# A change to a kernel

A Trainium2 kernel in raw Bass. Each change is traced through the code before it is run; then its result is given, and at the end why.

## The inputs

From the reference program:

~~~python
kernel_name = 'mk_decoder_preln_d1_seqx_r4_db1b48'
~~~

The reference program's inputs, by name, type and shape:

~~~text
x: float32 [4, 1024, 256]
ctx_1024: float32 [4, 77, 256]
L0_attn_Wq: float32 [256, 256]
L0_attn_Wk: float32 [256, 256]
L0_attn_Wv: float32 [256, 256]
L0_attn_Wo: float32 [256, 256]
L0_ffn_W_exp: float32 [256, 1024]
L0_ffn_b_exp: float32 [1024]
L0_ffn_up_weights: float32 [10, 512, 2, 2]
L0_ffn_up_bias: float32 [1024]
L0_ffn_down_weights: float32 [10, 512, 2, 2]
L0_ffn_W_con: float32 [1024, 256]
L0_ffn_b_con: float32 [256]
L0_ffn_down_bias: float32 [256]
~~~

## The kernel

This version passes the check below. Parts that the changes do not touch are left out, as marked.

~~~python
from contextlib import ExitStack
import concourse.bass as bass
from concourse import mybir
F32 = mybir.dt.float32
BF16 = mybir.dt.bfloat16
ALU = mybir.AluOpType
ACT = mybir.ActivationFunctionType
AX = mybir.AxisListType
P = 128
B, L, D = 4, 1024, 256
NH, HD = 16, 16
S = 77
HID = 1024
KD = D // P
TT = L // P
HALF = 512
HT = HID // P
NG = 4
GH = NH // NG
LEAD, LAST, AHEAD, SOON = 6, 8, 5, 4
# ... lines 21 to 24 left out
LN_EPS, Z_EPS = 1e-5, 1e-5
UPPER, LOWER = 39, 38
W_BLK, CB, EDGE = 26, 40, 8
# ... lines 28 to 30 left out
SPAN = 64 + UPPER
BIG = 1e30
N_STAGE, LOW = 10, 7
DC = D + 1
CH, GRP, RING, HOLD = 8, 8, 16, 32
PAIR, WAYS, LANES = 2, 2, 128
# ... lines 37 to 40 left out
def norm_units(kind, b, gap=0):
    pause, all_tiles = [("pause",)] * gap, (kind, b, 0, TT)
    return ([("stats", kind, b, i) for i in range(TT // 2)] + [("variance",) + all_tiles] + pause + [("root",) + all_tiles] + pause
            + [("rstd",) + all_tiles] + [("normal", kind, b, i) for i in range(TT // 2)])
# ... lines 45 to 47 left out
    return (add + [("stats", kind, b, i), ("stats", kind, b, j), ("variance",) + tiles, ("root",) + tiles, ("rstd",) + tiles,
                   ("normal", kind, b, i), ("normal", kind, b, j), (turn, b, i), (turn, b, j)] + end)
def half_parts(kind, turn, b, first):
    def part(h):
        tiles = (kind, b, TT // 2 * h, TT // 2 * (h + 1))
        i, j = 2 * h, 2 * h + 1
        return ([("stats", kind, b, i), ("stats", kind, b, j), ("variance",) + tiles, ("root",) + tiles],
                [("rstd",) + tiles, ("normal", kind, b, i), ("normal", kind, b, j), (turn, b, i), (turn, b, j)])
    return part(first), part(1 - first)
def whole_norm(kind, turn, b):
    tiles, pairs = (kind, b, 0, TT), range(TT // 2)
    return ([("stats", kind, b, i) for i in pairs] + [("variance",) + tiles, ("root",) + tiles],
            [("rstd",) + tiles] + [("normal", kind, b, i) for i in pairs] + [(turn, b, i) for i in range(4)])
def half_norms(kind, turn, b, adds, first=0):
    (s0, n0), (s1, n1) = half_parts(kind, turn, b, first)
    a0, a1 = adds[2 * first:2 * first + 2], adds[2 - 2 * first:4 - 2 * first]
    return a0 + s0 + a1 + n0 + s1 + n1
def woven(parts, fill, weight=None):
# ... lines 66 to 72 left out
def balanced(parts, rows, pe_time, dve_time):
# ... lines 74 to 77 left out
    for n, units in enumerate(parts):
        units = list(units)
        spent, passed = spent + dve[n], passed + pe[n]
        while left and (spent + dve_time(left[0]) / 2 <= total * passed / sum(pe) or n == len(parts) - 1):
            spent += dve_time(left[0])
            units.append(left.pop(0))
# ... lines 84 to 91 stand in the diff
def spread(steps, fill, due=()):
    due = dict(due)
    fill = in_halves(fill)
    size = lambda u: SIZE[u[1]] / 2 if u[0] == "half" else SIZE[u[0]] / (2 if u[0] in HALVED else 1)
    total, done, out = sum(size(u) for u in fill), 0, []
    left = list(fill)
    for n, units in enumerate(steps):
        units = list(units)
        must = max([k + 1 for k, u in enumerate(left) if due.get(u, len(steps)) <= n], default=0)
        while left and (must > 0 or done + size(left[0]) / 2 <= total * (n + 1) / len(steps) or n == len(steps) - 1):
            done += size(left[0])
            units.append(left.pop(0))
            must -= 1
        out.append(units)
    return out
def flat(parts):
    return [u for units in parts for u in units]
def make_plan():
    ns = len(attention_steps())
    turns = lambda b: [("turn_x", b, i) for i in range(4)]
    front = lambda b, gap=2: norm_units("x", b, gap) + turns(b) + [("qk", b, i) for i in range(8)]
    values = lambda b: [("value", b, i) for i in range(TT // 2)]
    both = lambda b: [("scores", b, 0, a) for a in range(2)]
    wo = lambda b: [("wo", b, i) for i in range(TT // 2)]
# ... lines 116 to 124 left out
    along = lambda b: [("along", b, i) for i in range(TT // 2)]
    ready = lambda b: along(b) + norm_units("ffn", b) + [("turn_f", b, i) for i in range(4)] + [("base", b)]
    quick_ready = lambda b, first: half_norms("ffn", "turn_f", b, along(b), first) + [("base", b)]
    chain = lambda u: [("chain", u, k, 0) for k in range(1, LOW)] + [("chain", u, LOW - 1, 1)]
    pairs = lambda u, st: [("mix", u, st, r) for r in range(HT // 2)]
    up = [("up", m) for m in range(HT)]
# ... lines 131 to 136 left out
    qc = L // HALF
    whole, short = ns // NG, ns // NG // (qc + 1)
    value_due = lambda b: {("value", b, i): (2 * i if i < 2 else short + 2 * i) for i in range(TT // 2)}
    wo_due = lambda b: {("wo", b, i): whole + short - 1 if i < 2 else 2 * whole - 1 for i in range(TT // 2)}
    context, order = [("context", i) for i in range(B)], [("order", i) for i in range(B)]
    w1 = [("w1", i) for i in range(4)]
# ... lines 143 to 166 stand in the diff
    def matrix_time(u):
        if u[0] == "scores":
            return 4.4 * width(u[2]) / HALF
        if u[0] == "products":
            return 10.5 * width(u[2]) / HALF
        return SIZE.get(u[1] if u[0] == "half" else u[0], 0) / (2 if u[0] == "half" or u[0] in HALVED else 1)
    def vector_time(u):
        if u[0] == "products":
            g, tokens, kt = pairs_of[u[2]]
# ... lines 176 to 197 stand in the diff
    (s0, n0), (s1, n1) = half_parts("ffn", "turn_f", 2, 1)
    a = along(2)
    plan += outs(1, 1)[:1] + a[2:] + s0 + a[:2] + outs(1, 1)[1:] + n0[:-2] + s1 + n0[-2:]
    plan += hidden(2, 1)[:SOON] + n1 + [("base", 2)] + hidden(2, 1)[SOON:]
    plan += flat(woven(singles(hidden(2, 0)), ready(3))) + outs(2, 1) + outs(2, 0)
    plan += hidden(3, 0) + hidden(3, 1) + outs(3, 0) + outs(3, 1)
    plan = flat([u, ("gelu",) + u[1:]] if u[0] == "hidden" and u not in early_hidden else [u] for u in plan)
# ... lines 205 to 207 left out
def layer(nc, x, ctx_in, Wq, Wk, Wv, Wo, W_exp, b_exp, up_w, up_b, down_w, W_con, b_con, down_b, out):
    steps = attention_steps()
# ... lines 210 to 212 left out
    NO = len(last_of)
# ... lines 214 to 217 left out
    plan = make_plan()
    item_of = {u: k for k, u in enumerate(u for u in plan if u[0] in ITEM_KINDS)}
    normals = [u for u in plan if u[0] == "normal"]
    normal_of = {u[1:]: k for k, u in enumerate(normals)}
# ... lines 222 to 233 left out
    def later(what, b):
        return 1 if what == "ffn" and b < PAIR else 0
# ... lines 236 to 240 left out
    def bank(*unit):
        return item_of[unit] % 2
    qk_dram = nc.dram_tensor("qk_parts", (B, 2, PARTS, D, L), BF16, kind="Internal").ap()
    dist_dram = nc.dram_tensor("dist", (B // PAIR, WAYS, PAIR, 32 * T * CB), F32, kind="Internal").ap()
# ... lines 245 to 252 left out
    def rows_of(way):
        return slice(64 * way, 64 * way + UPPER)
    with ExitStack() as ctx:
        def sb(name, shape, dt=F32):
            return ctx.enter_context(nc.sbuf_tensor(name, shape, dt))
        def sem(name):
            return ctx.enter_context(nc.semaphore(name))
        X = sb("X", [P, B, TT, D])
        CTX = sb("CTX", [SPAN, B, D])
# ... lines 262 to 268 stand in the diff
        ZT = sb("ZT", [P, HALF // 32])
        MIXA = sb("MIXA", [P, 8, DC])
        FOLD = sb("FOLD", [P, 8 * DC + HT * P + 2 * LOW * 2 * HT + 2 * 4 * 3 * 4 + 2 * HT])
        W2E = sb("W2E", [P, HT, DC])
        MORE = sb("MORE", [P, 2 * CH * CB + GRP * CB // 2])
        STATS = [sb("STATS", [P, TT, 6]), sb("STATS2", [P, TT, 6])]
        MV = [sb("MV", [P, TT, 2]), sb("MV2", [P, TT, 2])]
# ... lines 276 to 281 stand in the diff
        PLACE = sb("PLACE", [LANES, CB + 1])
        FIRST = sb("FIRST", [LANES, CB + 1], BF16)
        XX = sb("XX", [P, TT * D + KD * L])
        XN = XX[:, 0:TT * D].rearrange("p (t d) -> p t d", t=TT)
        XNT = XX[:, TT * D:TT * D + KD * L].rearrange("p (k t) -> p k t", k=KD)
        ARENA = sb("ARENA", [P, ARENA_WORDS])
        at = [0]
        def view(words, dt=F32, of=None):
            of = ARENA if of is None else of
            a = of[:, at[0]:at[0] + words]
            at[0] += words
            assert at[0] <= of.shape[1], at[0]
            return a if dt == F32 else a.bitcast(dt)
# ... lines 295 to 304 left out
        REACH = view(RING * (CB + 1) // 2, BF16, FOLD)[0:LANES].rearrange("p (t c) -> p t c", t=RING)
        TWO = view(RING * CB // 2, BF16, FOLD)[0:LANES].rearrange("p (t c) -> p t c", t=RING)
# ... lines 307 to 318 left out
        LANE = view(32, of=MORE)[0:LANES]
        ALLOF = view(32, of=MORE)[0:LANES]
        ONE = view(2, of=MORE)[0:LANES]
        at[0] = 0
# ... lines 323 to 330 stand in the diff
        at[0] = parts_end
        R1 = view(HALF)
        WQKV = view(KD * 3 * D).rearrange("p (k n) -> p k n", k=KD)
        before_path = at[0] - HALF - KD * 3 * D
        SPARE = view(PAIR * (W_BLK * CB - L))
# ... lines 336 to 353 left out
        XB = view(TT * D).rearrange("p (t d) -> p t d", t=TT)
# ... lines 355 to 366 left out
        psW = ctx.enter_context(nc.psum_tensor("psW", [P, 2, HALF], F32))
        s_const = sem("s_const")
        s_w_in = sem("s_w_in")
        s_wo_in = sem("s_wo_in")
        s_ones = sem("s_ones")
        s_ctx_in = sem("s_ctx_in")
# ... lines 373 to 378 stand in the diff
        s_var = sem("s_var")
        s_sd = sem("s_sd")
        s_xn = sem("s_xn")
        s_part1 = sem("s_part1")
# ... lines 383 to 385 left out
        s_qk = sem("s_qk")
        s_sq = sem("s_sq")
        s_mask = sem("s_mask")
        s_av = sem("s_av")
# ... lines 390 to 395 stand in the diff
        s_kind = sem("s_kind")
        s_lanes = sem("s_lanes")
        s_upto = sem("s_upto")
        s_mark = sem("s_mark")
# ... lines 400 to 405 left out
        s_path_out = [[sem(f"s_path_out{w}_{i}") for i in range(2)] for w in range(B // PAIR)]
        s_pt_in = [[sem(f"s_pt_in{b}_{h}") for h in range(2)] for b in range(B)]
# ... lines 408 to 411 left out
        s_base = sem("s_base")
        s_bias = sem("s_bias")
# ... lines 414 to 434 left out
                (1, 9): (W1R, W2E), (1, 8): (W2E, W1R), (1, 7): (W1R, W2E)}
        mix_of = {u[1:]: k for k, u in enumerate(u for u in plan if u[0] == "mix" or (u[0] == "up" and u[1] % 2))}
        def mixed(u, st, r):
            return mix_of[(2 * r + 1,) if (u, st) == (0, LOW) else (u, st, r)] + 1
# ... lines 439 to 445 stand in the diff
                sp.dma_start(W2E.rearrange("p m d -> p (m d)")[u * LOW * HT:(u + 1) * LOW * HT, 0:256],
                             w[0:LOW].rearrange("s (m q) o i -> (s m) (q o i)", m=HT)).then_inc(s_coef_in, 16)
                sp.dma_start(W2E.rearrange("p m d -> p (m d)")[12 * u:12 * (u + 1), 256:768],
                             w[LOW:N_STAGE].rearrange("s (r p) o i -> (s r) (p o i)", p=P)).then_inc(s_coef_in, 16)
                sp.dma_start(ROWB[HT * u:HT * (u + 1)], (b_exp, up_b)[u].rearrange("(m p) -> m p", p=P)).then_inc(s_coef_in, 16)
            sp.dma_start(WE.rearrange("p u j q -> p (u j q)")[:, 0:KD * HID].rearrange("p (k h) -> p k h", k=KD),
                         W_exp.rearrange("(k p) h -> p k h", p=P)).then_inc(s_we_in, 16)
            sp.dma_start(BIAS[:], b_con.rearrange("(a n) -> a n", a=1).to_broadcast([P, D])).then_inc(s_bias_in, 16)
            sp.dma_start(BIAS2, down_b.rearrange("(a n) -> a n", a=1).to_broadcast([P, D])).then_inc(s_bias_in, 16)
            def later_inputs():
                sp.dma_start(CTX[0:S], ctx_in.rearrange("b s d -> s b d")).then_inc(s_ctx_in, 16)
# ... lines 457 to 460 left out
                sp.wait_ge(s_const, N_CONST)
                sp.dma_start(dist_dram.rearrange("w y i (p n) -> p (w y i) n", p=P),
                             ZERO.unsqueeze(1).to_broadcast([P, B * WAYS, FILL])).then_inc(s_zero, 16)
            def parts_out(b, m):
                for i in range(2):
                    sp.wait_ge(s_split, b * 8 + 4 * m + 2 * i + 2)
                    dst = qk_dram[b, i].rearrange("c (m p) t -> m p c t", m=2)[m]
                    sp.dma_start(dst, QP[:, m, i]).then_inc(s_parts_out, 16)
                sp.wait_ge(s_parts_out, b * 64 + 32 * (m + 1))
            def stack_in(b, g):
                if b * NG + g >= 2:
                    sp.wait_ge(s_qk, (b * NG + g - 1) * 2 * NS // NG)
                for slot in range(len(Q_PART)):
                    rows = slice(slot, STACK, len(Q_PART))
                    for i, (dst, part) in enumerate(((QST, Q_PART), (KST, K_PART))):
                        src = qk_dram[b, i, part[slot]].rearrange("(g j d) t -> g d j t", g=NG, j=GH)[g]
                        sp.dma_start(dst[rows, g % 2], src).then_inc(s_stack[g % 2], 16)
            def dist_out(b, h):
                sp.wait_ge(s_edge, b // PAIR + 1)
                if b == 0 and h == 0:
                    sp.wait_ge(s_zero, 16)
                for n, way in enumerate((h, 1 - h)):
# ... lines 483 to 489 stand in the diff
                for lanes, marks in ((slice(0, 64), MARK), (slice(64, 128), TURNED)):
                    sp.dma_start(by_lane(path_dram, w)[lanes, g * GRP:(g + 1) * GRP], marks[lanes, n % 2]).then_inc(s_path_out[w][n % 2], 16)
            def path_in(b, late):
                if b < PAIR:
                    sp.wait_ge(s_ready, ready("value", B - 1, TT // 2 - 1))
                    sp.wait_ge(s_split, 8 * B)
                else:
                    sp.wait_ge(s_ready, ready("along", b - PAIR, TT // 2 - 1))
                groups = T // GRP - (0 if late else early // GRP)
                for i in range(2):
                    sp.wait_ge(s_path_out[b // PAIR][i], 16 * WAYS * ((groups + 1 - i) // 2))
                for way, marks in enumerate((by_row(path_dram, b, 0), by_row_mirrored(path_dram, b))):
                    turn = early if way == 0 else W_BLK - early
                    blocks = slice(0, turn) if late != way else slice(turn, W_BLK)
                    sp.dma_start(PT[rows_of(way), b % PAIR].rearrange("p (w c) -> p w c", c=CB)[:, blocks], marks[:, blocks]
                                 ).then_inc(s_pt_in[b][late], 16)
            def distances(w, k):
                if k < 2:
                    for i in range(PAIR):
                        for h in range(2):
                            sp.wait_ge(s_dist_out[PAIR * w + i][h][h if k == 0 else 1 - h], 16)
                    if w and k == 0:
                        for j in range(2):
                            sp.wait_ge(s_path_out[0][j], 16 * WAYS * ((T // GRP + 1 - j) // 2))
                else:
                    sp.wait_ge(s_row, w * (T + 1) + (k - 1) * CH + 1)
                sp.dma_start(DSK[:, k % 2], by_lane(dist_dram, w)[:, k * CH:(k + 1) * CH]).then_inc(s_dsk_in[k % 2], 16)
# ... lines 517 to 520 left out
            for at_unit, u in enumerate(plan):
# ... lines 522 to 546 left out
                elif kind == "out":
                    _, b, i = u
                    if not on_both(b, i):
                        sp.wait_ge(s_free[bank(*u)], made(*u))
                        sp.dma_start(out[b].rearrange("(t p) d -> p t d", p=P)[:, 2 * i:2 * i + 2], OUTB[:, i % 2]).then_inc(s_out[i % 2], 16)
            for i in range(2):
                sp.wait_ge(s_out[i], 16 * B * TT // 4)
        @block.gpsimd
        def _(pool):
            n_const = [0]
            def const(ins):
# ... lines 558 to 564 stand in the diff
            const(pool.memset(SPARE, 0.0))
            pool.wait_ge(s_const, n_const[0])
            const(pool.affine_select(out=IDENT[:], in_=IDENT[:], compare_op=ALU.not_equal, fill=1.0, base=0,
                                     pattern=[[-1, P]], channel_multiplier=1))
            for q in range(PAIR * WAYS):
                pool.wait_ge(s_const, n_const[0])
                const(pool.affine_select(out=CORNER[:], in_=CORNER[:], compare_op=ALU.not_equal, fill=0.0,
                                         base=-32 * q, pattern=[[0, 1]], channel_multiplier=1))
# ... lines 573 to 577 left out
            def lane_tables():
# ... lines 579 to 586 left out
                for q in range(PAIR * WAYS):
                    lanes, way = slice(32 * q, 32 * q + 32), q // PAIR
                    step(pool.affine_select(out=LASTROW[lanes], in_=LASTROW[lanes], compare_op=ALU.not_equal, fill=1.0,
                                            base=1 - way, pattern=[[-1, n]], channel_multiplier=1))
                    step(pool.affine_select(out=KEEP[lanes], in_=KEEP[lanes], compare_op=ALU.is_ge, fill=0.0,
                                            base=1 - way, pattern=[[-1, n]], channel_multiplier=1))
                    step(pool.iota(PLACE[lanes], [[2 * way - 1, CB + 1]], 1 if way else 2 * L, CB if way else -CB,
                                   allow_small_or_imprecise_dtypes=True))
                    step(pool.affine_select(out=LASTROW[lanes, 0:1], in_=LASTROW[lanes, 0:1], compare_op=ALU.is_ge, fill=1.0,
                                            base=W_BLK - 1, pattern=[[0, 1]], channel_multiplier=-1))
            def x_in(b):
                pool.dma_start(X[:, b], x[b].rearrange("(t p) d -> p t d", p=P)).then_inc(s_x_in[b], 16)
            def choose(n):
                _, g, k, _ = chains[n]
                st = LOW - 1 - k if g == 0 else k
                if n < 3:
                    pool.wait_ge(s_ready, ready("coef", 1))
                elif g == 1:
                    pool.wait_ge(s_pair, mixed(0, N_STAGE - 1, HT // 2 - 1))
                if n >= 3:
                    old = chains[n - 3]
                    pool.wait_ge(s_ready, ready(*old) if old[2] < LOW - 1 else ready("chain", old[1], LOW - 1, 1))
# ... lines 609 to 618 left out
            for u in plan:
# ... lines 620 to 622 left out
                elif kind == "turn_s" and u[1] % PAIR == 0 and u[2] == 0:
                    b = u[1]
                    pool.wait_ge(s_parts_out, 64 * max(b + 2, 3))
                    if b:
# ... lines 627 to 644 stand in the diff
                        choose(n)
                elif u == ("value", 0, 0):
                    x_in(1)
                    lane_tables()
                elif kind == "qk" and u[1] in (1, 2) and u[2] == 0:
# ... lines 650 to 657 left out
                elif kind == "w1" and u[1] == 3:
                    for i in range(4):
                        pool.wait_ge(s_free[bank("w1", i)], made("w1", i))
                    pool.dma_start(W1R[:, :, 0:D], W_con.rearrange("(m p) d -> p m d", p=P)).then_inc(s_wcon_in, 16)
        @block.scalar
        def _(act):
            for u in plan:
                kind = u[0]
                if kind == "root":
                    _, what, b, t0, t1 = u
                    act.wait_ge(s_var, norm_of[u[1:]] + 1)
                    nc.scalar.activation(SD[later(what, b)][:, t0:t1], VE[later(what, b)][:, t0:t1], ACT.Sqrt).then_inc(s_sd, 1)
                elif kind == "turn_x":
# ... lines 671 to 673 left out
                    nc.scalar.activation(XNT[:, k, h * HALF:(h + 1) * HALF], psW[:, bank(*u)], ACT.Copy).then_inc(s_free[bank(*u)], 1)
                elif kind == "qk":
# ... lines 676 to 679 left out
                    if i == 0 and b == 3:
                        for way in range(WAYS):
                            act.wait_ge(s_dist_out[1][0][way], 16)
                            act.wait_ge(s_dist_out[1][1][way], 16)
# ... lines 684 to 686 left out
                elif kind == "scores":
# ... lines 688 to 693 left out
                    nc.scalar.activation(A[:, (2 * G + a) % A_PAIRS, :, 0:N], psS[:, a, :, 0:N], ACT.Square).then_inc(s_sq, 1)
                elif kind == "value":
                    _, b, i = u
                    act.wait_ge(s_ready, ready(*u))
                    for j in range(2):
                        ins = nc.scalar.activation(V1[:, 2 * i + j, :, 0:HD],
                                                   psW[:, bank(*u), j * D:(j + 1) * D].rearrange("p (h e) -> p h e", h=NH), ACT.Copy)
                    ins.then_inc(s_free[bank(*u)], 1)
                elif kind == "turn_s":
                    _, b, i = u
                    h, k = i // 2, i % 2
# ... lines 705 to 713 stand in the diff
                    act.wait_ge(s_ready, ready(*u))
                    nc.scalar.activation(XFT[b % 2][:, k, h * HALF:(h + 1) * HALF], psW[:, bank(*u)], ACT.Copy).then_inc(s_free[bank(*u)], 1)
                elif kind == "dist":
                    _, b, h = u
                    if b and h == 0:
                        for way in range(WAYS):
# ... lines 720 to 726 stand in the diff
                                         ).then_inc(s_free[bank(*u)], 1)
                    act.wait_ge(s_free[bank(*u)], made(*u))
                    for way in (h, 1 - h):
                        cells = DN[rows_of(way), EDGE + (h if way == 0 else 1 - h) * HALF:EDGE + ((h if way == 0 else 1 - h) + 1) * HALF]
                        nc.scalar.activation(cells if way == 0 else cells[:, ::-1], DSQ[rows_of(way)], ACT.Sqrt).then_inc(s_dn, 1)
                elif kind == "up" and u[1] % 2 == 0:
                    m = u[1]
                    act.wait_ge(s_ready, ready(*u))
                    nc.scalar.activation(W1R[:, m], psW[:, bank(*u), 0:DC], ACT.Copy, scale=weight(0, LOW, 0, 0, m // 2)).then_inc(s_part, 1)
                    nc.scalar.activation(W1R[:, m + 1], psW[:, bank(*u), 0:DC], ACT.Copy, scale=weight(0, LOW, 1, 0, m // 2)
                                         ).then_inc(s_free[bank(*u)], 1)
                elif kind == "mix":
# ... lines 739 to 741 left out
                    if (g, st) == (1, N_STAGE - 1):
                        act.wait_ge(s_wcon_in, 16)
                        act.wait_ge(s_ready, ready("chain", 1, LOW - 1, 1))
                    else:
                        before = (st - 1 if g == 0 else st + 1)
                        act.wait_ge(s_pair, mixed(g, before, HT // 2 - 1))
                        if (g, before) == (0, LOW):
                            act.wait_ge(s_free[bank("up", HT - 1)], made("up", HT - 1))
# ... lines 750 to 753 left out
                elif kind == "out" and on_both(*u[1:]):
# ... lines 755 to 759 left out
                    nc.scalar.activation(OUTB[:, i % 2].rearrange("p t d -> p (t d)"), psW[:, bank(*u)], ACT.Copy).then_inc(s_free[bank(*u)], 1)
                    act.wait_ge(s_free[bank(*u)], made(*u))
                    nc.scalar.dma_start(out[b].rearrange("(t p) d -> p t d", p=P)[:, 2 * i:2 * i + 2], OUTB[:, i % 2]).then_inc(s_out[i % 2], 16)
                elif kind == "gelu":
# ... lines 764 to 769 left out
                    nc.scalar.activation(HGE[:, h, m], psS[:, (n % 4) // 2, n % 2], ACT.Gelu,
                                         bias=BEFF[:, m:m + 1]).then_inc(s_gelu, 1)
        @block.vector
        def _(dve):
            n_vec = [0]
            def vec(ins):
                ins.then_inc(s_vec, 1)
                n_vec[0] += 1
            def settled():
                dve.wait_ge(s_vec, n_vec[0])
# ... lines 780 to 869 left out
            def backward(w, t):
                n = T - 1 - t
                below, row, two = REACH[:, (t + 1) % RING] if n else FIRST[:], REACH[:, t % RING], TWO[:, t % RING]
# ... lines 873 to 882 left out
            def mark(w, g):
# ... lines 884 to 890 left out
                if n >= 2:
                    dve.wait_ge(s_path_out[w][n % 2], 16 * WAYS * (n // 2))
# ... lines 893 to 896 left out
            for u in plan:
# ... lines 898 to 901 left out
                if kind == "context":
                    got = got[:, 0:KD * S].rearrange("p (k s) -> p k s", k=KD)
                    nc.vector.tensor_scalar(CTXT[:, u[1], :, rows_of(0)], got[:, :, 0:UPPER], -2.0, None, ALU.mult)
                    nc.vector.tensor_scalar(CTXT[:, u[1], :, 64:64 + LOWER][:, :, ::-1], got[:, :, UPPER:S], -2.0, None, ALU.mult).then_inc(freed, 1)
                elif kind == "order":
                    _, b = u
                    nc.vector.tensor_scalar(CTX[:, b], got[0:SPAN, 0:D], -0.5, None, ALU.mult).then_inc(freed, 1)
                    dve.wait_ge(freed, made(*u))
                    sq = R1[0:SPAN, 0:D]
                    vec(nc.vector.tensor_tensor(out=sq, in0=CTX[:, b], in1=CTX[:, b], op=ALU.mult))
# ... lines 912 to 917 stand in the diff
                        nc.vector.tensor_tensor(out=BIAS[:], in0=BIAS[:], in1=BIAS2, op=ALU.add).then_inc(s_bias, 1)
                    nc.vector.tensor_copy(MIXA[:, 2 * u[1]:2 * u[1] + 2, 0:D], got.rearrange("p (r d) -> p r d", r=2)
                                          ).then_inc(freed, 1)
                elif kind == "stats":
# ... lines 922 to 927 stand in the diff
                        dve.wait_ge(s_free[bank("along", b, i)], made("along", b, i))
                    for t in (2 * i, 2 * i + 1):
                        ins = nc.vector.bn_stats(STATS[later(what, b)][:, t], X[:, b, t])
                    vec(ins)
                elif kind == "variance":
                    _, what, b, t0, t1 = u
# ... lines 934 to 936 left out
                    vec(ins)
                    settled()
                    nc.vector.tensor_scalar(VE[later(what, b)][:, t0:t1], MV[later(what, b)][:, t0:t1, 1], LN_EPS, None, ALU.add).then_inc(s_var, 1)
                elif kind == "rstd":
                    _, what, b, t0, t1 = u
# ... lines 942 to 947 stand in the diff
                        dve.wait_ge(s_ready, turned(*u[1:]))
                    for t in (2 * i, 2 * i + 1):
                        ins = nc.vector.tensor_scalar(XN[:, t], X[:, b, t], MV[later(what, b)][:, t, 0:1], RS[later(what, b)][:, t:t + 1],
                                                      ALU.subtract, ALU.mult)
                    ins.then_inc(s_xn, 1)
                elif kind == "qk":
# ... lines 954 to 957 left out
                    if i == 0 and b == 3:
                        for way in range(WAYS):
                            dve.wait_ge(s_dist_out[1][0][way], 16)
                            dve.wait_ge(s_dist_out[1][1][way], 16)
# ... lines 962 to 965 left out
                    nc.vector.scalar_tensor_tensor(out=R1, in0=psW[:, bank(*u)], scalar=0.25 if s == 0 else 1.0,
                                                   in1=part[0], op0=ALU.mult, op1=ALU.subtract).then_inc(s_free[bank(*u)], 1)
                    dve.wait_ge(s_free[bank(*u)], made(*u))
# ... lines 969 to 974 left out
                elif kind in ("wo", "along"):
                    _, b, i = u
                    xs = X[:, b, 2 * i:2 * i + 2]
                    nc.vector.tensor_tensor(out=xs, in0=xs, in1=got.rearrange("p (t d) -> p t d", t=2),
                                            op=ALU.add).then_inc(freed, 1)
                elif kind == "bits":
                    dve.wait_ge(s_const, N_CONST)
# ... lines 982 to 1009 left out
                elif kind == "chain":
# ... lines 1011 to 1017 left out
                    for x in range(nv):
                        ins = nc.vector.tensor_tensor(out=to[:, x], in0=src[:, x],
                                                      in1=COEFL[:, g, st, vs.start + x].unsqueeze(2).to_broadcast([P, HT, n]), op=ALU.mult)
                    ins.then_inc(freed, 1)
                elif kind == "up":
                    if u[1] % 2:
                        m = u[1]
                        dve.wait_ge(s_part, mixed(0, LOW, m // 2))
                        dve.wait_ge(s_free[bank("up", m - 1)], made("up", m - 1))
                        nc.vector.scalar_tensor_tensor(out=W1R[:, m - 1], in0=got[:, 0:DC], scalar=weight(0, LOW, 0, 1, m // 2),
                                                       in1=W1R[:, m - 1], op0=ALU.mult, op1=ALU.add).then_inc(s_pair, 1)
                        nc.vector.scalar_tensor_tensor(out=W1R[:, m], in0=got[:, 0:DC], scalar=weight(0, LOW, 1, 1, m // 2),
                                                       in1=W1R[:, m], op0=ALU.mult, op1=ALU.add).then_inc(freed, 1)
                elif kind == "mix":
# ... lines 1032 to 1034 left out
                    cols = slice(0, DC if g == 0 else D)
                    if (g, st) == (0, LOW + 1):
                        dve.wait_ge(s_free[bank("up", HT - 1)], made("up", HT - 1))
                    dve.wait_ge(s_part, mixed(g, st, r))
                    for o, d in enumerate((a, c)):
                        ins = nc.vector.scalar_tensor_tensor(out=new[:, d, cols], in0=old[:, c, cols], scalar=weight(g, st, o, 1, r),
                                                             in1=new[:, d, cols], op0=ALU.mult, op1=ALU.add)
                    ins.then_inc(s_pair, 1)
                elif kind == "down":
                    nc.vector.tensor_copy(W2E[:, 2 * u[1]:2 * u[1] + 2, 0:D], got.rearrange("p (m d) -> p m d", m=2)).then_inc(freed, 1)
# ... lines 1045 to 1053 left out
                elif kind == "meet":
                    meet(*u[1:])
                elif kind == "backward":
                    backward(*u[1:])
                elif kind == "out" and not on_both(*u[1:]):
# ... lines 1059 to 1065 stand in the diff
                                            in1=got.rearrange("p (t d) -> p t d", t=2), op=ALU.add).then_inc(freed, 1)
        @block.tensor
        def _(pe):
            pe.wait_ge(s_const, N_CONST)
            pe.wait_ge(s_ones, 1)
# ... lines 1071 to 1083 left out
            def products(b, n):
# ... lines 1085 to 1088 left out
                if g == 0:
                    pe.wait_ge(s_free[bank("value", b, kt // 2)], made("value", b, kt // 2))
# ... lines 1091 to 1093 left out
                if kt == 0 and o >= 2:
                    pe.wait_ge(s_o_read, o - 1)
# ... lines 1096 to 1101 left out
            for u in plan:
# ... lines 1103 to 1108 left out
                if kind in ITEM_KINDS:
                    if item_of[u] >= 2 and begins:
                        pe.wait_ge(s_free[bank(*u)], item_of[u] // 2)
                    W = psW[:, bank(*u)]
# ... lines 1113 to 1128 left out
                elif kind in ("turn_x", "turn_s", "turn_f"):
                    _, b, i = u
                    h, k = i // 2, i % 2
                    what = {"turn_x": "x", "turn_s": "student", "turn_f": "ffn"}[kind]
# ... lines 1133 to 1135 left out
                elif kind == "qk":
                    _, b, i = u
                    m, s, h = i // 4, (i // 2) % 2, i % 2
                    if i == 0 and begins:
                        pe.wait_ge(s_free[bank("turn_x", b, 3)], made("turn_x", b, 3))
# ... lines 1141 to 1156 left out
                elif kind == "wo":
# ... lines 1158 to 1162 left out
                    for j in share(2):
                        t = 2 * i + j
                        for g in range(2):
                            ins = nc.tensor.matmul(W[:, j * D:(j + 1) * D], ONT[:, g, t * P:(t + 1) * P], WOP[:, g],
                                                   start=g == 0, stop=g == 1)
# ... lines 1168 to 1181 stand in the diff
                        for k in range(4):
                            n = 2 * LOW * HT
                            ins = nc.tensor.transpose(W[0:64, k * n:(k + 1) * n], RAWL[:, k], IDENT[0:n, 0:n])
                    elif u[1] == 1:
# ... lines 1186 to 1188 left out
                    else:
                        pe.wait_ge(s_free[bank("coef", 0)], made("coef", 0))
# ... lines 1191 to 1193 left out
                elif kind == "chain":
# ... lines 1195 to 1197 left out
                    pe.wait_ge(s_free[bank(*prev)], made(*prev))
# ... lines 1199 to 1201 left out
                elif kind == "up":
                    if u[1] == 0:
                        for w in range(2):
                            pe.wait_ge(s_free[bank("chain", 0, LOW - 1, w)], made("chain", 0, LOW - 1, w))
                        pe.wait_ge(s_free[bank("coef", 1)], made("coef", 1))
                    ins = nc.tensor.matmul(W[:, 0:DC], MATRIX[:, u[1]], MIXA[:, u[1]], start=True, stop=True)
                elif kind == "down":
                    if u[1] == 0:
                        pe.wait_ge(s_pair, mixed(1, LOW, HT // 2 - 1))
                        for w in range(2):
                            pe.wait_ge(s_free[bank("chain", 1, LOW - 1, w)], made("chain", 1, LOW - 1, w))
# ... lines 1213 to 1221 left out
                elif kind == "along":
                    _, b, i = u
                    for late in range(2):
                        pe.wait_ge(s_pt_in[b][late], 16 * WAYS)
# ... lines 1226 to 1229 left out
                elif kind == "hidden":
                    _, b, h, m = u
                    n = hidden_of[b, h, m]
                    if m == 0:
                        pe.wait_ge(s_free[bank("turn_f", b, 2 * h + 1)], made("turn_f", b, 2 * h + 1))
                    if n >= 4:
                        pe.wait_ge(s_gelu, n - 3)
                    for k in range(KD):
                        ins = nc.tensor.matmul(psS[:, (n % 4) // 2, n % 2], W1E[:, k, m * P:(m + 1) * P],
                                               XFT[b % 2][:, k, h * HALF:(h + 1) * HALF], start=k == 0, stop=k == KD - 1)
                    ins.then_inc(s_hid, 1)
                elif kind == "out":
                    _, b, i = u
# ... lines 1243 to 1261 stand in the diff
FROM_RIGHT = list(range(1, 32)) + [31]
_INS = ['x', 'ctx_1024', 'L0_attn_Wq', 'L0_attn_Wk', 'L0_attn_Wv', 'L0_attn_Wo', 'L0_ffn_W_exp', 'L0_ffn_b_exp',
        'L0_ffn_up_weights', 'L0_ffn_up_bias', 'L0_ffn_down_weights', 'L0_ffn_W_con', 'L0_ffn_b_con', 'L0_ffn_down_bias']
def kernel(**inputs):
# ... lines 1266 to 1278 left out
~~~

## The check

Each version is built for the chip and then run in the instruction-level simulator with its race detector on. The run must end, and the outputs must be finite and agree with the reference within bounds. A version can fail by a data race, a semaphore race, a deadlock, NaN or inf, wrong values, a read of memory that it has not written, or a refusal by the build. The simulator fills memory that was never written with NaN and refuses most reads of bytes that still belong to an earlier tile. The race detector takes semaphore waits and drains, with what follows from them, as order. Queue order serves between TensorE's matmuls and transposes, except in the row-tile case below; on another engine it does not order a compute instruction's write after an earlier compute instruction's read, whatever the distance. It also counts as data races, when nothing orders them, two engines on one PSUM bank and 32-partition quadrant, reads included; two matmuls from different row tiles of one tiling mode into one bank and quadrant; and two Pool instructions in which different Q7 cores both read or both write the same 16 partitions, the cores being counted from each operand's start partition. A wait on an engine's compute instruction covers its earlier compute instructions. Most reads of SBUF or PSUM bytes last written under another tensor's name are refused, padding included.

## Change 1, to the kernel above

~~~diff
--- before.py
+++ after.py
@@ -84,8 +84,8 @@
         out.append(units)
     return out
 HALVED = ("qk", "value", "wo", "dist")
-SIZE = dict(qk=17, value=17, wo=17, dist=34, turn_x=5, turn_s=5, turn_f=5, along=9, up=5, w1=5, down=9, chain=5, coef=9, context=2, order=2, w_exp=5,
-            mix=9, bias=4, stats=3, variance=2, root=1, rstd=1, normal=3, pause=4)
+SIZE = dict(qk=17, value=17, wo=17, dist=30, turn_x=5, turn_s=5, turn_f=5, along=9, up=5, w1=5, down=9, chain=5, coef=9, context=2, order=2, w_exp=5,
+            mix=9, bias=4, stats=3, variance=2, root=1, rstd=1, normal=3, pause=4, base=0)
 VECTOR = dict(qk=18, wo=7, along=7, stats=8, variance=12, rstd=2, normal=8, forward=8, backward=8, moves=12, meet=65, half=0)
 def in_halves(units):
     return [v for u in units for v in ([("half",) + u, u] if u[0] in HALVED else [u])]
@@ -143,24 +143,27 @@
     side = [("qk", 0, i) for i in range(8)]
     links = chain(0)
     wexp = [("w_exp", i) for i in range(4)]
-    plan = norm_units("x", 0, 0) + [("bits",)] + turns(0) + [("coef", i) for i in range(3)] + side[:4]
+    (s0, n0), (s1, n1) = half_parts("x", "turn_x", 0, 0)
+    plan = s0 + s1[:2] + n0[:3] + s1[2:] + n0[3:] + n1[:3] + [("coef", 0), ("coef", 1)] + n1[3:] + [("bits",), ("coef", 2)] + side[:4]
     plan += flat([a, c] for a, c in zip(side[4:] + values(0)[:3], links)) + values(0)[3:] + wexp + both(0)
     norm_x = lambda b: norm_units("x", b)
     qk = lambda b: [("qk", b, i) for i in range(8)]
+    with_values = lambda last, b: last[:-2] + [last[-2] + values(b)[:1], last[-1] + values(b)[1:2]]
     two = lambda a, b: flat([x, y] for x, y in zip(a, b))
     nx, links = norm_x(1), chain(1)
-    fill = (up + context + nx[:4] + order + nx[4:5] + pairs(0, 8)[:2] + nx[5:6] + pairs(0, 8)[2:] + nx[6:] + turns(1)
-            + two(qk(1), pairs(0, 9)) + [("bias",)] + qk(1)[4:5] + w1 + two(links, qk(1)[5:]) + links[3:]
+    fill = (flat([up[2 * i], up[2 * i + 1], context[i]] for i in range(B)) + nx[:2] + order[:1] + nx[2:4] + order[1:2] + nx[4:5] + pairs(0, 8)[:1]
+            + order[2:3] + nx[5:6] + pairs(0, 8)[1:2] + order[3:] + nx[6:] + pairs(0, 8)[2:] + turns(1)
+            + two(pairs(0, 9), qk(1)) + [("bias",)] + qk(1)[4:5] + w1 + two(links, qk(1)[5:]) + links[3:]
             + pairs(1, 9) + pairs(1, 8) + pairs(1, 7) + [("down", i) for i in range(HT // 2)])
     steps = steps_of(0)
-    plan += flat(spread(steps[:-3], fill)) + flat(steps[-3:-1]) + both(1) + steps[-1]
+    plan += flat(spread(steps[:-3], fill)) + flat(with_values(steps[-3:-1], 1)) + both(1) + steps[-1]
     nx, ns0, v, w = norm_x(2), norm_units("student", 0), values(1), wo(0)
-    fill = (v[:2] + w[:2] + nx[:4] + v[2:3] + nx[4:5] + v[3:] + nx[5:6] + w[2:3] + nx[6:] + w[3:] + ns0[:4] + turns(2)
-            + qk(2)[:2] + ns0[4:5] + qk(2)[2:4] + ns0[5:6] + qk(2)[4:6] + ns0[6:] + qk(2)[6:] + [("pause",)] * 3
+    fill = (w[:2] + nx[:4] + v[2:3] + nx[4:5] + v[3:] + nx[5:6] + w[2:3] + nx[6:] + w[3:] + ns0[:4] + turns(2)
+            + qk(2)[:2] + ns0[4:5] + qk(2)[2:4] + ns0[5:6] + qk(2)[4:6] + ns0[6:] + qk(2)[6:] + [("pause",)] * 6
             + [("turn_s", 0, 0), ("turn_s", 0, 1), ("dist", 0, 0)])
     steps, hb = steps_of(1), half_back(1, 0)
     plan += flat(spread(steps[:-8], fill, {**value_due(1), **wo_due(0)}))
-    plan += flat(spread(steps[-8:-1], hb[:5] + [("turn_s", 0, 2), ("turn_s", 0, 3)] + hb[5:6] + [("dist", 0, 1)] + hb[6:]))
+    plan += flat(with_values(spread(steps[-8:-1], hb[:5] + [("turn_s", 0, 2), ("turn_s", 0, 3)] + hb[5:6] + [("dist", 0, 1)] + hb[6:]), 2))
     plan += both(2) + steps[-1]
     pairs_of = attention_steps()
     width = lambda n: min(HALF, (pairs_of[n][1] + 1) * HALF - pairs_of[n][2] * P)
@@ -176,22 +179,23 @@
             return (16 + 7 * (g % 2)) * ((kt + 1) * P == (tokens + 1) * HALF)
         return VECTOR.get(u[0], 0)
     steps, nx, v, hb = steps_of(2), norm_x(3), values(2), half_back(1, 1)
-    third = (spread(steps[:LEAD], v[:1] + hb[:5] + v[1:2] + hb[5:9] + v[2:3] + hb[9:], value_due(2))
+    third = (spread(steps[:LEAD], hb[:5] + v[2:3] + hb[5:], value_due(2))
              + spread(steps[LEAD:-8], nx[:4] + v[3:] + nx[4:5] + [("pause",)] * 3 + nx[5:6] + [("pause",)] + nx[6:] + [("pause",)] * 3
                       + turns(3) + qk(3), {u: n - LEAD for u, n in value_due(2).items()})
-             + steps[-8:-2] + [steps[-2] + both(3)] + steps[-1:])
+             + with_values(steps[-8:-1], 3) + [both(3) + steps[-1]])
     steps, v, h0, h1 = steps_of(3), values(3), half_back(2, 0), half_back(2, 1)
-    fourth = spread(steps[:-LAST], v[:2] + h0[:4] + v[2:3] + h0[4:5] + v[3:] + h0[5:6] + h1[:1] + h0[6:9] + h1[1:4] + h0[9:11] + h1[4:5]
+    fourth = spread(steps[:-LAST], h0[:4] + v[2:3] + h0[4:5] + v[3:] + h0[5:6] + h1[:1] + h0[6:9] + h1[1:4] + h0[9:11] + h1[4:5]
                     + h0[11:] + h1[5:9] + [("pause",)] * 3 + h1[9:], {**value_due(3), **wo_due(2)})
     plan += flat(third[:LEAD]) + flat(balanced(third[LEAD:] + fourth[:-AHEAD], warp(0), matrix_time, vector_time)) + flat(fourth[-AHEAD:])
     (sa, na), (sb, nb) = half_parts("ffn", "turn_f", 0, 1)
+    first_base, second_base = [("base", 0)], [("base", 1)]
     a, hb, other, along_other = along(0), half_back(3, 0), norm_units("ffn", 1), along(1)
-    plan += flat(spread(steps[-LAST:-1], hb[:5] + a[2:] + hb[5:9] + sa[:3] + a[:1] + sa[3:] + hb[9:11] + a[1:2] + na[:3] + hb[11:] + sb[:3]
-                        + na[3:] + sb[3:] + nb + along_other[2:] + other[2:4])) + steps[-1]
+    plan += flat(spread(steps[-LAST:-1], hb[:5] + a[2:] + hb[5:9] + sa[:3] + a[:1] + sa[3:] + hb[9:11] + a[1:2] + na[:3] + sb[:3]
+                        + hb[11:] + sb[3:] + na[3:] + along_other[2:] + nb + first_base + other[2:4])) + steps[-1]
     second, early_hidden = warp(1), hidden(0, 0)[:SOON]
     ahead = half_norm("student", "turn_s", 3, 1, [], [("dist", 3, 1)])
-    plan += along_other[:2] + wo(3)[2:3] + other[:2] + ahead[:1] + wo(3)[3:] + early_hidden[:SOON - 1] + ahead[1:7] + other[4:6]
-    plan += ahead[7:-1] + early_hidden[SOON - 1:] + ahead[-1:] + other[6:] + [("turn_f", 1, i) for i in range(4)]
+    plan += along_other[:2] + early_hidden[:1] + wo(3)[2:3] + other[:2] + ahead[:1] + wo(3)[3:] + early_hidden[1:] + ahead[1:7] + other[4:6]
+    plan += ahead[7:] + other[6:] + second_base + [("turn_f", 1, i) for i in range(4)]
     plan += [("gelu",) + u[1:] for u in early_hidden]
     pieces = singles(hidden(0, 0)[SOON:] + hidden(0, 1) + outs(0, 0) + outs(0, 1) + hidden(1, 0) + hidden(1, 1) + outs(1, 0))
     plan += flat(woven(pieces, second, [4 if piece[0][0] == "out" else 1 for piece in pieces]))
@@ -262,7 +266,6 @@
         CTXT = sb("CTXT", [P, B, KD, SPAN])
         AA = sb("AA", [SPAN, B])
         IDENT = sb("IDENT", [P, P])
-        ONES = sb("ONES", [P, P])
         WOP = sb("WOP", [P, 2, D])
         BIAS = sb("BIAS", [P, D])
         BEFF = sb("BEFF", [P, HT])
@@ -276,6 +279,7 @@
         VE = [sb("VE", [P, TT]), sb("VE2", [P, TT])]
         SD = [sb("SD", [P, TT]), sb("SD2", [P, TT])]
         RS = [sb("RS", [P, TT]), sb("RS2", [P, TT])]
+        LESS = sb("LESS", [P, B, TT])
         CORNER = sb("CORNER", [LANES, 1])
         LASTROW = sb("LASTROW", [LANES, T - FINAL])
         KEEP = sb("KEEP", [LANES, T - FINAL])
@@ -323,8 +327,7 @@
         MARK = view(2 * GRP * CB, of=MORE)[0:LANES].rearrange("p (u t c) -> p u t c", u=2, t=GRP)
         at[0] = 0
         def view_back():
-            return (view(KD * L).rearrange("p (k t) -> p k t", k=KD), view(KD * L).rearrange("p (k t) -> p k t", k=KD),
-                    view(HALF), view(W_BLK * CB))
+            return view(KD * L).rearrange("p (k t) -> p k t", k=KD), view(HALF), view(W_BLK * CB)
         QP = view(2 * 2 * PARTS * L // 2, BF16).rearrange("p (m s c t) -> p m s c t", m=2, s=2, c=PARTS)
         parts_end, at[0] = at[0], 0
         BACK = [view_back()] * B
@@ -373,6 +376,7 @@
         s_we_in = sem("s_we_in")
         s_bias_in = sem("s_bias_in")
         s_x_in = [sem(f"s_x_in{b}") for b in range(B)]
+        s_x_rest = sem("s_x_rest")
         s_ready = sem("s_ready")
         s_free = [sem("s_free_even"), sem("s_free_odd")]
         s_vec = sem("s_vec")
@@ -390,6 +394,7 @@
         s_o_read = sem("s_o_read")
         s_ont = sem("s_ont")
         s_dn = sem("s_dn")
+        s_less = sem("s_less")
         s_dist_out = [[[sem(f"s_dist_out{b}_{h}_{way}") for way in range(WAYS)] for h in range(2)] for b in range(B)]
         s_zero = sem("s_zero")
         s_edge = sem("s_edge")
@@ -439,7 +444,8 @@
         block = ctx.enter_context(nc.Block())
         @block.sync
         def _(sp):
-            sp.dma_start(X[:, 0], x[0].rearrange("(t p) d -> p t d", p=P)).then_inc(s_x_in[0], 16)
+            for h in range(2):
+                sp.dma_start(X[:, 0, 4 * h:4 * h + 4], x[0].rearrange("(t p) d -> p t d", p=P)[:, 4 * h:4 * h + 4]).then_inc(s_x_rest if h else s_x_in[0], 16)
             for i, w in enumerate((Wq, Wk, Wv)):
                 sp.dma_start(WQKV[:, :, i * D:(i + 1) * D], w.rearrange("(k p) n -> p k n", p=P)).then_inc(s_w_in, 16)
             for u, w in enumerate((up_w, down_w)):
@@ -483,7 +489,7 @@
                     blocks = slice(0, MID) if h == way else slice(MID, W_BLK)
                     sp.wait_ge(s_dn, 2 * (b * 2 + h) + n + 1)
                     sp.dma_start(by_row(dist_dram, b, way)[:, blocks],
-                                 BACK[b][3][rows_of(way)].rearrange("p (w c) -> p w c", c=CB)[:, blocks]).then_inc(s_dist_out[b][h][way], 16)
+                                 BACK[b][2][rows_of(way)].rearrange("p (w c) -> p w c", c=CB)[:, blocks]).then_inc(s_dist_out[b][h][way], 16)
             def path_out(w, g):
                 n = T // GRP - 1 - g
                 sp.wait_ge(s_path, w * T // GRP + n + 1)
@@ -558,7 +564,6 @@
                 ins.then_inc(s_const, 1)
                 n_const[0] += 1
             const(pool.memset(IDENT[:], 0.0))
-            const(pool.memset(ONES[:], 1.0))
             const(pool.memset(ZERO, BIG))
             const(pool.memset(CORNER[:], BIG))
             const(pool.memset(CTXT[:], 0.0))
@@ -627,18 +632,18 @@
                         for h in range(2):
                             for way in range(WAYS):
                                 pool.wait_ge(s_dist_out[b - 1][h][way], 16)
-                    pool.memset(BACK[b][3][0:SPAN, 0:EDGE], BIG)
-                    pool.memset(BACK[b][3][0:SPAN, EDGE + L:], BIG).then_inc(s_edge, 1)
+                    pool.memset(BACK[b][2][0:SPAN, 0:EDGE], BIG)
+                    pool.memset(BACK[b][2][0:SPAN, EDGE + L:], BIG).then_inc(s_edge, 1)
                 elif kind == "base":
                     b = u[1]
-                    if b == PAIR:
-                        pool.wait_ge(s_o_read, B * NO)
-                    else:
+                    pool.wait_ge(s_xn, max(normal_of["ffn", b, i] for i in range(TT // 2)) + 1)
+                    pool.wait_ge(s_bias, 1)
+                    if b > PAIR:
                         for i in range(2):
                             pool.wait_ge(s_free[bank("out", b - 1, i)], max(made("out", b - 1, i), made("out", b - 1, i + 2)))
-                    pool.wait_ge(s_xn, max(normal_of["ffn", b, i] for i in range(TT // 2)) + 1)
-                    pool.wait_ge(s_bias, 1)
-                    pool.tensor_tensor(out=XB, in0=X[:, b], in1=BIAS[:].unsqueeze(1).to_broadcast([P, TT, D]), op=ALU.add
+                    elif b == PAIR:
+                        pool.wait_ge(s_o_read, B * NO)
+                    pool.tensor_tensor(out=X[:, b] if b < PAIR else XB, in0=X[:, b], in1=BIAS[:].unsqueeze(1).to_broadcast([P, TT, D]), op=ALU.add
                                        ).then_inc(s_base, 1)
                 elif kind == "coef" and u[1] == 1:
                     for n in range(2):
@@ -705,9 +710,8 @@
                     if i == 0 and b + 1 < B:
                         act.wait_ge(s_parts_out, 64 * max(b + 2, 3))
                     act.wait_ge(s_ready, ready(*u))
-                    SNT, SQT = BACK[b][0:2]
-                    nc.scalar.activation(SNT[:, k, h * HALF:(h + 1) * HALF], psW[:, bank(*u)], ACT.Copy)
-                    nc.scalar.activation(SQT[:, k, h * HALF:(h + 1) * HALF], psW[:, bank(*u)], ACT.Square).then_inc(s_free[bank(*u)], 1)
+                    SNT = BACK[b][0]
+                    nc.scalar.activation(SNT[:, k, h * HALF:(h + 1) * HALF], psW[:, bank(*u)], ACT.Copy).then_inc(s_free[bank(*u)], 1)
                 elif kind == "turn_f":
                     _, b, i = u
                     h, k = i // 2, i % 2
@@ -720,7 +724,7 @@
                             act.wait_ge(s_dist_out[b - 1][0][way], 16)
                             act.wait_ge(s_dist_out[b - 1][1][way], 16)
                     act.wait_ge(s_ready, ready(*u))
-                    DSQ, DN = BACK[b][2:4]
+                    DSQ, DN = BACK[b][1:3]
                     if b or h:
                         act.wait_ge(s_dn, 2 * (b * 2 + h))
                     nc.scalar.activation(DSQ[0:SPAN], psW[0:SPAN, bank(*u)], ACT.Relu, bias=AA[:, b:b + 1]
@@ -912,6 +916,8 @@
                     settled()
                     vec(nc.vector.tensor_reduce(AA[:, b:b + 1], sq, axis=AX.X, op=ALU.add))
                     settled()
+                    vec(nc.vector.tensor_scalar(AA[:, b:b + 1], AA[:, b:b + 1], float(D), None, ALU.add))
+                    settled()
                 elif kind == "w_exp":
                     if u[1] == 0:
                         dve.wait_ge(s_bias_in, 32)
@@ -922,6 +928,8 @@
                     _, what, b, i = u
                     if what == "x" and i == 0:
                         dve.wait_ge(s_x_in[b], 16)
+                    if what == "x" and (b, i) == (0, 2):
+                        dve.wait_ge(s_x_rest, 16)
                     if what == "student":
                         dve.wait_ge(s_free[bank("wo", b, i)], made("wo", b, i))
                     if what == "ffn":
@@ -942,6 +950,10 @@
                     dve.wait_ge(s_sd, norm_of[u[1:]] + 1)
                     vec(nc.vector.reciprocal(RS[later(what, b)][:, t0:t1], SD[later(what, b)][:, t0:t1]))
                     settled()
+                    if what == "student":
+                        inverse = RS[later(what, b)][:, t0:t1]
+                        nc.vector.scalar_tensor_tensor(out=LESS[:, b, t0:t1], in0=inverse, scalar=-D * LN_EPS, in1=inverse,
+                                                       op0=ALU.mult, op1=ALU.mult).then_inc(s_less, 2 * (t1 - t0) // TT)
                 elif kind == "normal":
                     _, what, b, i = u
                     if turned(*u[1:]) and i % 2 == 0:
@@ -1059,7 +1071,7 @@
                     _, b, i = u
                     n = out_of[b, i]
                     if n % 4 == 0:
-                        dve.wait_ge(s_base, b - PAIR + 1)
+                        dve.wait_ge(s_base, b + 1)
                     if n >= 2:
                         dve.wait_ge(s_out[n % 2], 16 * (n // 2))
                     nc.vector.tensor_tensor(out=OUTB[:, i % 2], in0=XB[:, 2 * i:2 * i + 2],
@@ -1168,14 +1180,16 @@
                 elif kind == "dist":
                     _, b, h = u
                     cols = slice(h * HALF, (h + 1) * HALF)
-                    SNT, SQT = BACK[b][0:2]
+                    SNT = BACK[b][0]
                     if begins:
                         pe.wait_ge(s_free[bank("turn_s", b, 2 * h + 1)], made("turn_s", b, 2 * h + 1))
                         for k in range(KD):
                             nc.tensor.matmul(W[0:SPAN], CTXT[:, b, k], SNT[:, k, cols], start=k == 0, stop=False)
                     if ends:
-                        for k in range(KD):
-                            ins = nc.tensor.matmul(W[0:SPAN], ONES[:, 0:SPAN], SQT[:, k, cols], start=False, stop=k == KD - 1)
+                        pe.wait_ge(s_less, 2 * b + h + 1)
+                        for t in range(4):
+                            ins = nc.tensor.matmul(W[0:SPAN, t * P:(t + 1) * P], LESS[:, b, 4 * h + t:4 * h + t + 1].to_broadcast([P, SPAN]), IDENT[:],
+                                                   start=False, stop=t == 3)
                 elif kind == "coef":
                     if u[1] == 0:
                         pe.wait_ge(s_coef_in, 16 * 6)
@@ -1243,19 +1257,18 @@
                     h = i // 2
                     summed = on_both(b, i)
                     if summed:
-                        pe.wait_ge(s_bias, 1)
+                        pe.wait_ge(s_base, b + 1)
                     pe.wait_ge(s_gelu, hidden_end(b, h))
                     for j in range(2):
                         c, sums = (2 * (i % 2) + j) * P, W[:, j * D:(j + 1) * D]
                         if summed:
                             nc.tensor.matmul(sums, IDENT[:], X[:, b, 2 * i + j], start=True, stop=False)
-                            nc.tensor.matmul(sums, ONES[0:1], BIAS[0:1], start=False, stop=False)
                         for m in range(HT):
                             ins = nc.tensor.matmul(sums, HGE[:, h, m, c:c + P], W2E[:, m, 0:D],
                                                    start=m == 0 and not summed, stop=m == HT - 1)
                 if kind in ITEM_KINDS and ends:
                     ins.then_inc(s_ready, 1)
-N_CONST = 6 + 1 + PAIR * WAYS
+N_CONST = 5 + 1 + PAIR * WAYS
 ARENA_WORDS = 29216
 FROM_LEFT = [W_BLK] + list(range(W_BLK - 1)) + list(range(W_BLK, 32))
 MIRROR = list(reversed(range(W_BLK))) + list(range(W_BLK, 32))
~~~

### Trace

1. The hunks, in diff order.
 - `SIZE`: `dist` becomes 30 and `base=0` is added.
 - The first x norm is split into two halves. `coef` 0 and 1 move before `turn_x` 2 and 3, and `bits` moves after them.
 - Context, order, stats and mix units are reordered.
 - `with_values` moves `value` units 0 and 1 of the next batch into the end of the current attention (V1, psW).
 - The tail is reordered and `base` units are added for batches 0 and 1.
 - `ONES` is removed, `LESS` is added, and `BACK` shrinks from four views to three.
 - `s_x_rest` and `s_less` are new, and the X load of batch 0 is split in two.
 - `base` writes X in place for b < 2.
 - The squares `SQT` are dropped from `turn_s`, AA gains `float(D)`, and `dist` adds LESS through IDENT.
 - `out` waits on `s_base` at b+1, and `N_CONST` loses 1.

2. Constants. The pool consts were IDENT, ONES, ZERO, CORNER, CTXT and SPARE, six in all, and now they are five. One affine_select and four CORNER selects follow, so 5+1+4 = 10 agrees with `N_CONST`. The printed uses of ONES (`dist`, `out`) are both gone. SBUF loses 128 words per partition and gains 32.

3. First norm. `s0` is stats 0 and 1, variance (0,4), root. Next come stats 2 and 3, then rstd (0,4), normals 0 and 1, variance (4,8), root, turn_x 0 and 1, rstd (4,8), normals 2 and 3, coef 0 and 1, turn_x 2 and 3. Could stats 2 read X before its load? The code has `if what == "x" and (b, i) == (0, 2): dve.wait_ge(s_x_rest, 16)`. The two DMAs use separate semaphores, each waited for at its full 16. Turn i covers half i//2, whose normals come first. Is turn_x 3 still the last turn, as the `qk` wait needs? It is, and a wait on that ACT copy covers ACT's earlier ones.

4. Does coef need `bits` first? The body of `bits` and the vector part of `coef` are left out. The PE waits for `s_const` at its start, so a vector read following a coef transpose inherits the constants. Nothing printed makes coef depend on bits.

5. Batch 0 fill. The loop over B=4 takes up[2i], up[2i+1], context[i], so all eight ups precede mix (0,8). nx has 11 units: the slices :2, 2:4, 4:5, 5:6 and 6: are complete and in order. The order slices :1, 1:2, 2:3, 3: and the pairs slices :1, 1:2, 2: are complete as well. Every order follows its context. `two` zips with four pairs, so qk(1)[:4] is taken and 4:5 and 5: follow. The AA add stands between two `settled()` calls.

6. Values moved early. V1 has one set of tiles. Value (1,0) overwrites tiles 0 and 1 after step -3, and (1,1) overwrites tiles 2 and 3 after step -2. Do products of batch 0 still read them? `short` and `value_due` give ascending key tiles, with tile 4 of the second token half due at step 8, so the last group ends 4,5,6,7. With 48 steps, tiles 0 to 3 are used by about step 43, while the values land after steps 45 and 46. ACT waits `s_ready` for the value, a PE instruction later in the queue than those products, so the write is ordered after the reads. The same holds for batches 2 and 3. turn_x(b) lies in earlier pieces: for batch 3 in `steps[LEAD:-8]`, before `steps[-8:-1]`. The fills now start at `v[2:3]` and `v[3:]`, so no value is duplicated or missing.

7. `BACK`. SNT is words 0–2048, DSQ 2048–2560, DN 2560–3600 (1040 = 8+1024+8). The old DN was 4608–5648, also inside the old four-view footprint. Could the new place meet QP data of the other m half? Pool and ACT wait `s_parts_out` at 64*max(b+2,3), the full count of batches 0 to 2 and then 3, both m halves. qk(3) waits for all `s_dist_out[1]`, which follows `s_dn`, the ACT reads of DSQ and, through them, the PE reads of SNT. The indices at `dist_out`, the pool memsets and `DSQ, DN` all changed together.

8. Arithmetic. The sum over d of xn² is D·var/(var+eps) = D − D·eps·rs². AA holds |c|²+D, and LESS holds −D·eps·rs·rs. The matmul with stationary `LESS[:, b, 4h+t]` broadcast to [P,103] and moving IDENT puts LESS of token p in column t*128+p on every row. The first matmul of the group starts over all 512 columns of the bank, so the four later ones accumulate. By the Trainium skill's PSUM page, of these fp32 matmuls only a first_mm one clears the bits, and the later four have `start=False`. The 4-byte operands lie in SBUF at partition 0.

9. `s_less`. A whole norm adds 2*8//8 = 2 and a half adds 1. Student 0 is whole (2), then (1,0) gives 3, (1,1) 4, (2,0) 5, and so on to (3,1), 8. Dist waits 2b+h+1: for (0,0) 1, for (2,0) 5, for (3,1) 8. In `fourth`, h0's rstd precedes h1's. Is RS overwritten while the LESS op reads it? The next reciprocal over those slots waits `s_sd`, which follows `s_var` of a later vector instruction, and `settled()` waits intervene. The reciprocal that feeds LESS is settled before it, as the Trainium skill's VectorE page requires of a same-engine read after write.

10. `base`. Pool order is 0, 1, 2, 3, so `s_base` reads b+1. Batch 0 writes X[:,0] after `s_xn` of its last ffn normal, which covers all DVE stats, adds and normals of that batch. BIAS is covered by `s_bias`. The PE reads X after `s_base` ≥ b+1, which replaces the BIAS matmul. For batch 2 the XB wait on `s_o_read` stays. The body of `on_both` is left out. The old DVE path waited `b - PAIR + 1` and read XB, which was built only for b ≥ 2, so b < 2 must be on both. Whether some b ≥ 2 is too, where X would lack the bias, no printed line shows.

11. Tail. nb carries turn_f(0,0) and (0,1), now before `first_base` and early_hidden[:1]. Hidden m=0 waits for turn_f (0,1). Four early hiddens are kept (1+3), with n < 4, so none waits for gelu. `ahead` has ten units, and 0, 1:7 and 7: cover them. turn_f(0,2) and (0,3) precede the student normals that reuse XN tiles 4–7. Stats 2 and 3 of ffn 1 follow along_other[2:]. The `base` size is needed in `spread` and present.

12. Weighing. No fault follows from the printed lines. The riskiest new accesses are the early V1 writes, closed by ACT's `act.wait_ge(s_ready, ready(*u))` behind the earlier products, and the moved DN, closed by the `s_parts_out` and `s_dist_out` waits. The leftover risk is in the hidden `on_both` and coef lines. The forecast is a pass.

Verdict before the run: it passes the check (chance of passing: 77 in 100).

### Result

The version passed the check. It also gave the right result on a Trainium2 chip.

## Why change 1 passed

A near version failed with a semaphore race:

~~~text
SemaphoreRace: DVE (I-2909) waits for semaphore $107 s_x_in0 >= 16, which can be met by SP (I-52) (incremented it to 16) and also by SP (I-53) (incremented it to 32): on hardware the wait may pass after either.
~~~

From that version to this one:

~~~diff
--- before.py
+++ after.py
@@ -377,4 +377,5 @@
         s_bias_in = sem("s_bias_in")
         s_x_in = [sem(f"s_x_in{b}") for b in range(B)]
+        s_x_rest = sem("s_x_rest")
         s_ready = sem("s_ready")
         s_free = [sem("s_free_even"), sem("s_free_odd")]
@@ -445,5 +446,5 @@
         def _(sp):
             for h in range(2):
-                sp.dma_start(X[:, 0, 4 * h:4 * h + 4], x[0].rearrange("(t p) d -> p t d", p=P)[:, 4 * h:4 * h + 4]).then_inc(s_x_in[0], 16)
+                sp.dma_start(X[:, 0, 4 * h:4 * h + 4], x[0].rearrange("(t p) d -> p t d", p=P)[:, 4 * h:4 * h + 4]).then_inc(s_x_rest if h else s_x_in[0], 16)
             for i, w in enumerate((Wq, Wk, Wv)):
                 sp.dma_start(WQKV[:, :, i * D:(i + 1) * D], w.rearrange("(k p) n -> p k n", p=P)).then_inc(s_w_in, 16)
@@ -926,6 +927,8 @@
                 elif kind == "stats":
                     _, what, b, i = u
-                    if what == "x" and (i == 0 or (b, i) == (0, 2)):
-                        dve.wait_ge(s_x_in[b], 16 * (i // 2 + 1))
+                    if what == "x" and i == 0:
+                        dve.wait_ge(s_x_in[b], 16)
+                    if what == "x" and (b, i) == (0, 2):
+                        dve.wait_ge(s_x_rest, 16)
                     if what == "student":
                         dve.wait_ge(s_free[bank("wo", b, i)], made("wo", b, i))
~~~

The easiest break was the split load of batch 0. Two `sp.dma_start` calls into `X[:, 0, 4 * h:4 * h + 4]` are issued with no wait between them. In the passing version each has its own counter, chosen by `s_x_rest if h else s_x_in[0]`. `stats` unit 0 waits `s_x_in[b]` at 16 for tiles 0 to 3, and unit 2 waits `s_x_rest` at 16 for tiles 4 to 7. Each wait can be met only by the full count of the load it guards.

The near version put both increments on `s_x_in[0]` and waited `16 * (i // 2 + 1)`: 16, then 32. The message names that first wait, DVE I-2909 at 16, which SP I-52 (to 16) and SP I-53 (to 32) can both meet. The rule comes from the message and from the Trainium skill's DMA page. One load runs on up to 16 engines that finish independently, and with two loads in flight on one semaphore a sum of 16 may mix their increments while the first load is incomplete. The wait at 32 needed both loads and is not the one reported. Stale tiles from the shared semaphore on a chip are likely, but not run.

The trace in hindsight. The forecast was right. Step 3 decided the place where the near version fails: it found separate semaphores, "each waited for at its full 16". Step 12 ranked the early V1 writes and the moved DN as riskiest instead, and did not list the split load. Recounts agree: 5+1+4 = 10 constants, 48 steps, DN at words 2560 to 3600 against 4608 to 5648 before, `s_less` ending at 8. Step 6 leans on the left-out bodies of `steps_of` and `attention_steps`, step 4 on the coef and bits bodies, step 10 on `on_both`. The pass settles those doubts for the checker; the correct chip result supports the values there.

To carry over. When one load is split into several DMAs in flight together, check that a wait meant for one part uses a semaphore that no other part increments; a shared count identifies only the completion of all of them.
